# A change to a kernel

A Trainium2 kernel in raw Bass. Each change is traced through the code before it is run; then its result is given, and at the end why.

## The inputs

From the reference program:

~~~python
kernel_name = 'mk_adj_preln_d1_adj_r2_53883b'
_drawn_inputs = setup_inputs
def setup_inputs(seed: int=0):
    np.random.seed(seed)
    _w = jnp.asarray
    def _rec_inputs():
        import jax
        import jax.numpy as jnp
        _gk = jax.random.key(seed)
        x = 8.953e-05 + 1 * jax.random.normal(jax.random.fold_in(_gk, 1), (5000, 64), jnp.float32)
        _w = (1.0 + jnp.arange(5000, dtype=jnp.float32)) ** (-0.5)
        _w = _w / _w.mean()
        _pij = jnp.clip(0.0032 * _w[:, None] * _w[None, :], 0.0, 1.0)
        _a = jax.random.uniform(jax.random.fold_in(_gk, 2), (5000, 5000)) < _pij
        _a = jnp.logical_or(_a, jnp.eye(5000, dtype=bool))
        _af = _a.astype(jnp.float32)
        _af = _af * jax.random.uniform(jax.random.fold_in(_gk, 3), (5000, 5000), jnp.float32, 0.05, 1)
        adj = _af
        return (x, adj)
    x, adj = _rec_inputs()
    def _L0_gnn_setup():
        import jax, jax.numpy as jnp
        import numpy as np
        N = 5000
        F = 64
        H = 64
        EPS = 1e-07
        key = jax.random.key(seed)
        k1, k2, k3, k4, k5 = jax.random.split(key, 5)
        x = jax.random.normal(k1, (N, F), dtype=jnp.float32)
        adj_matrix = jax.random.uniform(k2, (N, N), dtype=jnp.float32)
        num_neighbors = jax.random.uniform(k3, (N,), dtype=jnp.float32)
        fc_w = jax.random.normal(k4, (H, 2 * F), dtype=jnp.float32) / np.sqrt(2 * F)
        fc_b = jax.random.normal(k5, (H,), dtype=jnp.float32) * 0.01
        return {'x': x, 'adj_matrix': adj_matrix, 'num_neighbors': num_neighbors, 'fc_w': fc_w, 'fc_b': fc_b}
    _L0_gnn_all = _L0_gnn_setup()
    _L0_gnn_in = {k: v for k, v in _L0_gnn_all.items() if k in ('num_neighbors', 'fc_w', 'fc_b')}
    del _L0_gnn_all
    return {'x': x, 'adj': adj, 'L0_gnn_num_neighbors': _L0_gnn_in['num_neighbors'], 'L0_gnn_fc_w': _L0_gnn_in['fc_w'], 'L0_gnn_fc_b': _L0_gnn_in['fc_b']}
def setup_inputs(seed=0):
    import zlib
    import numpy as np
    out = dict(_drawn_inputs(seed))
    spreads = {}
    factors = {}
    for name, (base, spread) in spreads.items():
        noise = np.random.default_rng([zlib.crc32(name.encode()), seed]).standard_normal(out[name].shape)
        drawn = base * np.exp(spread * noise) if base else spread * noise
        out[name] = jnp.asarray(drawn.astype(out[name].dtype))
    for name, factor in factors.items():
        out[name] = (out[name] * factor).astype(out[name].dtype)
    return out
~~~

## The kernel

This version passes the check below.

~~~python
from contextlib import ExitStack
import numpy as np
import concourse.bass as bass
from concourse import mybir
ALU = mybir.AluOpType
ACT = mybir.ActivationFunctionType
F32 = mybir.dt.float32
F32R = mybir.dt.float32r
AX_X = mybir.AxisListType.X
P = 128
BANK = 512
BANK_TILES = BANK // P
RAW = 6
SPLITS = RAW - 1
HALVES = 3
PEEL = 9
ROUND = 8
LN_EPS = 1e-5
DIV_EPS = 1e-7
def gnn_layer(nc, x, adj_t, num_neighbors, fc_t, fc_b, out):
    N, F = x.shape
    CH = N // P
    REM = N - CH * P
    TILES = CH + 1
    assert 0 < REM <= 32 and TILES % ROUND == 0 and (CH - PEEL) % RAW == 0 and 2 * F == P
    GROUPS = [(0, 16, 0), (16, 16, 4), (32, 8, 2)]
    G = len(GROUPS)
    assert sum(g[1] for g in GROUPS) == TILES
    WIDE = GROUPS[0][1] * P
    LOOPS = (CH - PEEL) // RAW
    SELF_AT = 2
    FINISH_AT = (5, 8)
    def cols(g):
        t0, tiles, _ = GROUPS[g]
        return t0 * P, min(N, (t0 + tiles) * P) - t0 * P
    def banks(g):
        w = cols(g)[1]
        return [(GROUPS[g][2] + b, b * BANK, min(BANK, w - b * BANK)) for b in range(-(-w // BANK))]
    def split_index(q, s):
        return q * SPLITS + s
    def half_slot(s):
        return s % HALVES
    def half_slot_free(n, s):
        last = [s - d for d in range(1, RAW + 1) if (s - d) % RAW != SPLITS and half_slot((s - d) % RAW) == half_slot(s)][0]
        return n + (last - s) + 1
    with ExitStack() as ctx:
        def sb(name, shape, dt=F32):
            return ctx.enter_context(nc.sbuf_tensor(name, shape, dt))
        def sem(name):
            return ctx.enter_context(nc.semaphore(name))
        raw = [sb(f"raw{s}", [P, WIDE]) for s in range(RAW)]
        hi = [sb(f"hi{s}", [P, WIDE], F32R) for s in range(HALVES)]
        lo = [sb(f"lo{s}", [P, WIDE], F32R) for s in range(HALVES)]
        adj_rem = sb("adj_rem", [REM, WIDE])
        x_sb = sb("x_sb", [P, TILES, F])
        h_sb = sb("h_sb", [P, TILES, F])
        square = sb("square", [P, TILES, F])
        self_sb = sb("self_sb", [P, TILES, F])
        h_parts = sb("h_parts", [P, TILES, 2, F], F32R)
        w_split = [sb(f"w_split{s}", [P, 2 * F], F32R) for s in range(SPLITS)]
        w_plain = sb("w_plain", [P, 2 * F])
        w_rem = sb("w_rem", [REM, 2 * F])
        ht = [sb(f"ht{i}", [F + 1, ROUND * P]) for i in range(2)]
        sums = sb("sums", [P, WIDE])
        prod = sb("prod", [P, ROUND * F])
        w_self = sb("w_self", [F + 1, F])
        w_nbr = sb("w_nbr", [2 * F, F])
        nn = sb("nn", [P, TILES])
        rnn = sb("rnn", [P, TILES])
        ident = sb("ident", [P, P])
        mean = sb("mean", [P, TILES])
        var = sb("var", [P, TILES])
        std = sb("std", [P, TILES])
        rstd = sb("rstd", [P, TILES])
        psum = [ctx.enter_context(nc.psum_tensor(f"bank{b}", [P, BANK], F32)) for b in range(8)]
        T_BANKS, S_BANK, Y_BANK = (2, 3), 0, [1, 1, 0, 1, 0]
        x_cleared = sem("x_cleared")
        x_loaded = [sem("x_loaded_first"), sem("x_loaded_rest")]
        nn_cleared = sem("nn_cleared")
        nn_loaded = sem("nn_loaded")
        weights_loaded = sem("weights_loaded")
        raw_loaded = [sem(f"raw_loaded{s}") for s in range(RAW)]
        rem_loaded = sem("rem_loaded")
        ln_dve = sem("ln_dve")
        ln_act = sem("ln_act")
        ident_cleared = sem("ident_cleared")
        ident_ready = sem("ident_ready")
        ones_ready = sem("ones_ready")
        h_hi_done = sem("h_hi_done")
        h_lo_done = sem("h_lo_done")
        plain_cleared = sem("plain_cleared")
        rem_ready = sem("rem_ready")
        staged = sem("staged")
        hi_done = sem("hi_done")
        lo_done = sem("lo_done")
        pe_done = sem("pe_done")
        rem_done = sem("rem_done")
        ht_transposed = sem("ht_transposed")
        ht_copied = sem("ht_copied")
        self_summed = sem("self_summed")
        self_copied = sem("self_copied")
        sums_copied = sem("sums_copied")
        y_ready = sem("y_ready")
        combine = sem("combine")
        out_ready = sem("out_ready")
        stored = sem("stored")
        rnn_chain = sem("rnn_chain")
        table_loaded = sem("table_loaded")
        LN_OPS = 8
        PARTS = [(0, ROUND), (ROUND, TILES)]
        x_main = x[0:CH * P, :].rearrange("(p t) f -> p t f", t=CH)
        nn_main = num_neighbors[0:CH * P].rearrange("(p t) -> p t", t=CH)
        nn_rem = num_neighbors[CH * P:N].rearrange("(p t) -> p t", t=1)
        out_main = out[0:CH * P, :].rearrange("(p t) f -> p t f", t=CH)
        bias_row = fc_b.rearrange("(a f) -> a f", a=1)
        def bcast(v):
            return v.unsqueeze(2).to_broadcast([P, v.shape[1], F])
        def steps(eng, g, step, between=None):
            for c in range(PEEL):
                n = g * CH + c
                step(c, n, n // RAW, n % RAW)
                if between is not None:
                    between(c)
            with eng.Fori(0, LOOPS) as it:
                for j in range(RAW):
                    c0 = PEEL + j
                    n0 = g * CH + c0
                    step(it * RAW + c0, it * RAW + n0, it + n0 // RAW, n0 % RAW)
        def started(n, back):
            return not isinstance(n, int) or n >= back
        block = ctx.enter_context(nc.Block())
        @block.sync
        def _(sp):
            def load(g):
                c0, w = cols(g)
                def step(c, n, q, s):
                    if started(n, RAW):
                        if s < SPLITS:
                            sp.wait_ge(lo_done, split_index(q - 1, s) + 1)
                        else:
                            sp.wait_ge(pe_done, n - RAW + 1)
                    k0 = c * P
                    sp.dma_start(raw[s][:, 0:w], adj_t[bass.ds(k0, P), c0:c0 + w]).then_inc(raw_loaded[s], 16)
                return step
            def load_rem(g):
                c0, w = cols(g)
                if g:
                    sp.wait_ge(rem_done, g)
                sp.dma_start(adj_rem[:, 0:w], adj_t[CH * P:N, c0:c0 + w]).then_inc(rem_loaded, 16)
            def store(t0, t1):
                n_rows = min(t1, CH) - t0
                sp.dma_start(out_main[:, t0:t0 + n_rows, :], self_sb[:, t0:t0 + n_rows, :]).then_inc(stored, 16)
            sp.dma_start(x_sb[:, 0:ROUND, :], x_main[:, 0:ROUND, :]).then_inc(x_loaded[0], 16)
            sp.dma_start(x_sb[:, ROUND:CH, :], x_main[:, ROUND:CH, :]).then_inc(x_loaded[1], 16)
            sp.wait_ge(x_cleared, 1)
            sp.dma_start(x_sb[0:REM, CH, :], x[CH * P:N, :]).then_inc(x_loaded[1], 16)
            for g in range(G):
                steps(sp, g, load(g), lambda c, g=g: load_rem(g) if c == PEEL - 1 else None)
                if g:
                    t0, tiles, _ = GROUPS[g - 1]
                    sp.wait_ge(out_ready, (t0 + tiles) // ROUND)
                    store(t0, t0 + tiles)
            t0, tiles, _ = GROUPS[G - 1]
            sp.wait_ge(out_ready, TILES // ROUND)
            store(t0, t0 + tiles)
            sp.dma_start(out[CH * P:N, :], self_sb[0:REM, CH, :]).then_inc(stored, 16)
            sp.wait_ge(stored, 16 * (G + 1))
        @block.gpsimd
        def _(pool):
            nc.gpsimd.memset(ident[:], 0.0).then_inc(ident_cleared, 1)
            pool.wait_ge(ident_cleared, 1)
            nc.gpsimd.affine_select(out=ident[:], in_=ident[:], compare_op=ALU.not_equal, fill=1.0, base=0,
                                    pattern=[[-1, P]], channel_multiplier=1).then_inc(ident_ready, 1)
            pool.wait_ge(plain_cleared, 2)
            pool.wait_ge(h_hi_done, 1)
            pool.wait_ge(h_lo_done, 1)
            def step(c, n, q, s):
                if started(n, RAW):
                    pool.wait_ge(pe_done, n - RAW + 1)
                if s < SPLITS:
                    nc.gpsimd.tensor_copy(w_split[s][:].rearrange("p (a b f) -> p a b f", a=1, b=2),
                                          h_parts[:, bass.ds(c, 1), :, :]).then_inc(staged, 1)
                else:
                    nc.gpsimd.tensor_copy(w_plain[:, 0:F].rearrange("p (a f) -> p a f", a=1),
                                          h_sb[:, bass.ds(c, 1), :]).then_inc(staged, 1)
            def rest_of_h(c):
                if c == ROUND - 1:
                    pool.wait_ge(h_hi_done, 2)
                    pool.wait_ge(h_lo_done, 2)
                    nc.gpsimd.tensor_copy(w_rem[:, 0:F], h_sb[0:REM, CH, :]).then_inc(rem_ready, 1)
            for g in range(G):
                steps(pool, g, step, rest_of_h if g == 0 else None)
        @block.scalar
        def _(act):
            act.wait_ge(nn_cleared, 1)
            nc.scalar.activation(std[:, 0:1], nn[:, 0:1], ACT.Sqrt).then_inc(table_loaded, 1)
            act.wait_ge(table_loaded, 1)
            act.dma_start(nn[:, 0:CH], nn_main).then_inc(nn_loaded, 16)
            act.dma_start(nn[0:REM, CH:TILES], nn_rem).then_inc(nn_loaded, 16)
            act.dma_start(w_self[0:F, :], fc_t[0:F, :]).then_inc(weights_loaded, 16)
            act.dma_start(w_self[F:F + 1, :], bias_row).then_inc(weights_loaded, 16)
            act.dma_start(w_nbr[0:F, :], fc_t[F:2 * F, :]).then_inc(weights_loaded, 16)
            act.dma_start(w_nbr[F:2 * F, :], fc_t[F:2 * F, :]).then_inc(weights_loaded, 16)
            def high(g):
                w = cols(g)[1]
                def step(c, n, q, s):
                    if s == SPLITS:
                        return
                    act.wait_ge(raw_loaded[s], 16 * q + 16)
                    free = half_slot_free(n, s)
                    if not isinstance(free, int) or free > 0:
                        act.wait_ge(pe_done, free)
                    nc.scalar.activation(hi[half_slot(s)][:, 0:w], raw[s][:, 0:w], ACT.Copy).then_inc(hi_done, 1)
                return step
            def ln_square(part):
                t0, t1 = PARTS[part]
                act.wait_ge(ln_dve, LN_OPS * part + 3)
                nc.scalar.activation(square[:, t0:t1, :], h_sb[:, t0:t1, :], ACT.Square).then_inc(ln_act, 1)
            def ln_std(part):
                t0, t1 = PARTS[part]
                act.wait_ge(ln_dve, LN_OPS * part + 5)
                nc.scalar.activation(std[:, t0:t1], var[:, t0:t1], ACT.Sqrt).then_inc(ln_act, 1)
            def split_h(part):
                t0, t1 = PARTS[part]
                act.wait_ge(ln_dve, LN_OPS * (part + 1))
                nc.scalar.activation(h_parts[:, t0:t1, 0, :], h_sb[:, t0:t1, :], ACT.Copy).then_inc(h_hi_done, 1)
            def copy_ht(r):
                for i, b in enumerate(T_BANKS):
                    act.wait_ge(ht_transposed, 2 * r + i + 1)
                    if r >= 2 and i == 0:
                        act.wait_ge(self_summed, r - 1)
                    nc.scalar.activation(ht[r % 2][0:F, i * BANK:(i + 1) * BANK], psum[b][0:F, :],
                                         ACT.Copy).then_inc(ht_copied, 1)
            def copy_sums(g):
                act.wait_ge(rem_done, g + 1)
                if g:
                    act.wait_ge(y_ready, (GROUPS[g - 1][0] + GROUPS[g - 1][1]) // ROUND)
                for b, c0, w in banks(g):
                    nc.scalar.activation(sums[:, c0:c0 + w], psum[b][:, 0:w], ACT.Copy).then_inc(sums_copied, 1)
            ln_square(0)
            ln_std(0)
            split_h(0)
            for g in range(G):
                def between(c, g=g):
                    if g == 0 and 1 <= c <= 3:
                        (ln_square, ln_std, split_h)[c - 1](1)
                    if g == 1 and SELF_AT <= c < SELF_AT + TILES // ROUND:
                        copy_ht(c - SELF_AT)
                    if g and c == 1:
                        copy_sums(g - 1)
                steps(act, g, high(g), between)
            copy_sums(G - 1)
        @block.vector
        def _(dve):
            nc.vector.memset(x_sb[:, CH, :], 0.0).then_inc(x_cleared, 1)
            nc.vector.memset(nn[:], 1.0).then_inc(nn_cleared, 1)
            for i in range(2):
                nc.vector.memset(ht[i][F:F + 1, :], 1.0).then_inc(ones_ready, 1)
            nc.vector.memset(w_plain[:], 0.0).then_inc(plain_cleared, 1)
            nc.vector.memset(w_rem[:], 0.0).then_inc(plain_cleared, 1)
            def low(g):
                w = cols(g)[1]
                def step(c, n, q, s):
                    if s == SPLITS:
                        return
                    dve.wait_ge(hi_done, split_index(q, s) + 1)
                    i = half_slot(s)
                    nc.vector.tensor_tensor(lo[i][:, 0:w], raw[s][:, 0:w], hi[i][:, 0:w].bitcast(F32),
                                            ALU.subtract).then_inc(lo_done, 1)
                return step
            def invert_neighbors():
                dve.wait_ge(nn_loaded, 32)
                nc.vector.tensor_scalar(nn[:], nn[:], DIV_EPS, None, ALU.add).then_inc(rnn_chain, 1)
                dve.wait_ge(rnn_chain, 1)
                nc.vector.reciprocal(rnn[:], nn[:]).then_inc(rnn_chain, 1)
            def center(part):
                t0, t1 = PARTS[part]
                if part:
                    dve.wait_ge(x_loaded[1], 32)
                else:
                    dve.wait_ge(x_loaded[0], 16)
                nc.vector.tensor_reduce(mean[:, t0:t1], x_sb[:, t0:t1, :], AX_X, ALU.add).then_inc(ln_dve, 1)
                dve.wait_ge(ln_dve, LN_OPS * part + 1)
                nc.vector.tensor_scalar(mean[:, t0:t1], mean[:, t0:t1], 1.0 / F, None, ALU.mult).then_inc(ln_dve, 1)
                dve.wait_ge(ln_dve, LN_OPS * part + 2)
                nc.vector.tensor_tensor(h_sb[:, t0:t1, :], x_sb[:, t0:t1, :], bcast(mean[:, t0:t1]),
                                        ALU.subtract).then_inc(ln_dve, 1)
            def variance(part):
                t0, t1 = PARTS[part]
                dve.wait_ge(ln_act, 2 * part + 1)
                nc.vector.tensor_reduce(var[:, t0:t1], square[:, t0:t1, :], AX_X, ALU.add).then_inc(ln_dve, 1)
                dve.wait_ge(ln_dve, LN_OPS * part + 4)
                nc.vector.tensor_scalar(var[:, t0:t1], var[:, t0:t1], 1.0 / F, LN_EPS, ALU.mult,
                                        ALU.add).then_inc(ln_dve, 1)
            def normalize(part):
                t0, t1 = PARTS[part]
                dve.wait_ge(ln_act, 2 * part + 2)
                nc.vector.reciprocal(rstd[:, t0:t1], std[:, t0:t1]).then_inc(ln_dve, 1)
                dve.wait_ge(ln_dve, LN_OPS * part + 6)
                nc.vector.tensor_tensor(h_sb[:, t0:t1, :], h_sb[:, t0:t1, :], bcast(rstd[:, t0:t1]),
                                        ALU.mult).then_inc(ln_dve, 1)
                dve.wait_ge(ln_dve, LN_OPS * part + 7)
                nc.vector.tensor_scalar(h_sb[:, t0:t1, :], h_sb[:, t0:t1, :], 0.0, None, ALU.max).then_inc(ln_dve, 1)
            def low_h(part):
                t0, t1 = PARTS[part]
                dve.wait_ge(h_hi_done, part + 1)
                nc.vector.tensor_tensor(h_parts[:, t0:t1, 1, :], h_sb[:, t0:t1, :],
                                        h_parts[:, t0:t1, 0, :].bitcast(F32), ALU.subtract).then_inc(h_lo_done, 1)
            def copy_self(r):
                dve.wait_ge(self_summed, r + 1)
                nc.vector.tensor_copy(self_sb[:, r * ROUND:(r + 1) * ROUND, :],
                                      psum[S_BANK][:].rearrange("p (t f) -> p t f", f=F)).then_inc(self_copied, 1)
            def finish(r):
                t = slice(r * ROUND, (r + 1) * ROUND)
                p3 = prod[:].rearrange("p (t f) -> p t f", f=F)
                dve.wait_ge(y_ready, r + 1)
                if r == 0:
                    dve.wait_ge(rnn_chain, 2)
                nc.vector.tensor_tensor(p3, psum[Y_BANK[r]][:].rearrange("p (t f) -> p t f", f=F),
                                        bcast(rnn[:, t]), ALU.mult).then_inc(combine, 1)
                dve.wait_ge(combine, 2 * r + 1)
                dve.wait_ge(self_copied, r + 1)
                nc.vector.tensor_tensor(self_sb[:, t, :], p3, self_sb[:, t, :], ALU.add).then_inc(combine, 1)
                dve.wait_ge(combine, 2 * r + 2)
                nc.vector.scalar_tensor_tensor(self_sb[:, t, :], self_sb[:, t, :], 0.0, x_sb[:, t, :],
                                               ALU.max, ALU.add).then_inc(out_ready, 1)
            center(0)
            variance(0)
            normalize(0)
            low_h(0)
            for g in range(G):
                def between(c, g=g):
                    if g == 0 and c <= 3:
                        (center, variance, normalize, low_h)[c](1)
                    if g == 0 and c == PEEL - 1:
                        invert_neighbors()
                    if g == 1 and SELF_AT < c <= SELF_AT + TILES // ROUND:
                        copy_self(c - SELF_AT - 1)
                    if g and c in FINISH_AT:
                        finish(GROUPS[g - 1][0] // ROUND + FINISH_AT.index(c))
                steps(dve, g, low(g), between)
            finish(GROUPS[G - 1][0] // ROUND)
        @block.tensor
        def _(pe):
            def transpose_h(r):
                if r:
                    pe.wait_ge(ht_copied, 2 * r)
                else:
                    pe.wait_ge(sums_copied, len(banks(0)))
                for i in range(ROUND):
                    t = r * ROUND + i
                    b = T_BANKS[i // BANK_TILES]
                    last = nc.tensor.transpose(psum[b][0:F, (i % BANK_TILES) * P:(i % BANK_TILES + 1) * P],
                                               h_sb[:, t, :], ident[:])
                    if i % BANK_TILES == BANK_TILES - 1:
                        last.then_inc(ht_transposed, 1)
            def self_part(r):
                pe.wait_ge(ht_copied, 2 * (r + 1))
                if r:
                    pe.wait_ge(self_copied, r)
                for i in range(ROUND):
                    last = nc.tensor.matmul(psum[S_BANK][:, i * F:(i + 1) * F],
                                            ht[r % 2][:, i * P:(i + 1) * P], w_self[:], start=True, stop=True)
                last.then_inc(self_summed, 1)
            def neighbor_part(r, g):
                i0 = r * ROUND - GROUPS[g][0]
                before = sum(len(banks(k)) for k in range(g))
                pe.wait_ge(sums_copied, before + min(len(banks(g)), -(-(i0 + ROUND) // BANK_TILES)))
                users = [k for k in range(r) if Y_BANK[k] == Y_BANK[r]]
                if users:
                    pe.wait_ge(combine, 2 * users[-1] + 1)
                for i in range(ROUND):
                    last = nc.tensor.matmul(psum[Y_BANK[r]][:, i * F:(i + 1) * F],
                                            sums[:, (i0 + i) * P:(i0 + i + 1) * P], w_nbr[:], start=True, stop=True)
                last.then_inc(y_ready, 1)
            def remainder(g):
                pe.wait_ge(rem_loaded, 16 * (g + 1))
                for b, c0, w in banks(g):
                    last = nc.tensor.matmul(psum[b][:, 0:w], w_rem[:], adj_rem[:, c0:c0 + w], start=False, stop=True)
                last.then_inc(rem_done, 1)
            def multiply(g):
                def step(c, n, q, s):
                    first = isinstance(c, int) and c == 0
                    pe.wait_ge(staged, n + 1)
                    if s < SPLITS:
                        i = half_slot(s)
                        pe.wait_ge(hi_done, split_index(q, s) + 1)
                        for b, c0, w in banks(g):
                            nc.tensor.matmul(psum[b][:, 0:w], w_split[s][:], hi[i][:, c0:c0 + w],
                                             start=first, stop=False)
                        pe.wait_ge(lo_done, split_index(q, s) + 1)
                        for b, c0, w in banks(g):
                            last = nc.tensor.matmul(psum[b][:, 0:w], w_split[s][:], lo[i][:, c0:c0 + w],
                                                    start=False, stop=False)
                    else:
                        pe.wait_ge(raw_loaded[s], 16 * q + 16)
                        for b, c0, w in banks(g):
                            last = nc.tensor.matmul(psum[b][:, 0:w], w_plain[:], raw[s][:, c0:c0 + w],
                                                    start=first, stop=False)
                    last.then_inc(pe_done, 1)
                return step
            for g in range(G):
                if g == 2:
                    pe.wait_ge(ht_copied, 2 * (TILES // ROUND))
                def between(c, g=g):
                    if g == 1 and SELF_AT < c <= SELF_AT + TILES // ROUND:
                        self_part(c - SELF_AT - 1)
                    if g == 1 and SELF_AT <= c < SELF_AT + TILES // ROUND:
                        transpose_h(c - SELF_AT)
                    if g and c + 1 in FINISH_AT:
                        neighbor_part(GROUPS[g - 1][0] // ROUND + FINISH_AT.index(c + 1), g - 1)
                steps(pe, g, multiply(g), between)
                if g == 0:
                    pe.wait_ge(rem_ready, 1)
                    pe.wait_ge(ident_ready, 1)
                    pe.wait_ge(ones_ready, 2)
                    pe.wait_ge(weights_loaded, 64)
                remainder(g)
            neighbor_part(GROUPS[G - 1][0] // ROUND, G - 1)
def kernel(x, adj, L0_gnn_num_neighbors, L0_gnn_fc_w, L0_gnn_fc_b):
    import concourse.bacc as _bacc
    from concourse.bass_utils import run_bass_kernel_spmd as _run
    x = np.ascontiguousarray(x)
    n, f = x.shape
    whole = n // P * P
    order = np.concatenate([np.arange(whole).reshape(P, whole // P).T.ravel(), np.arange(whole, n)])
    arrays = {
        "x": x,
        "adj_t": np.ascontiguousarray(np.asarray(adj)[order][:, order].T),
        "num_neighbors": np.ascontiguousarray(L0_gnn_num_neighbors),
        "fc_t": np.ascontiguousarray(np.asarray(L0_gnn_fc_w).T),
        "fc_b": np.ascontiguousarray(L0_gnn_fc_b),
    }
    nc = _bacc.Bacc("TRN2", target_bir_lowering=False, num_devices=1)
    args = [nc.dram_tensor(k, v.shape, mybir.dt.from_np(v.dtype), kind="ExternalInput").ap() for k, v in arrays.items()]
    out = nc.dram_tensor("out", (n, f), F32, kind="ExternalOutput").ap()
    gnn_layer(nc, *args, out)
    r = _run(nc, [arrays], core_ids=[0])
    return r.results[0]["out"]
~~~

## The check

Each version is built for the chip and then run in the instruction-level simulator with its race detector on. The run must end, and the outputs must be finite and agree with the reference within bounds. A version can fail by a data race, a semaphore race, a deadlock, NaN or inf, wrong values, a read of memory that it has not written, or a refusal by the build. The simulator fills memory that was never written with NaN and refuses most reads of bytes that still belong to an earlier tile. The race detector takes semaphore waits and drains, with what follows from them, as order. Queue order serves between TensorE's matmuls and transposes, except in the row-tile case below; on another engine it does not order a compute instruction's write after an earlier compute instruction's read, whatever the distance. It also counts as data races, when nothing orders them, two engines on one PSUM bank and 32-partition quadrant, reads included; two matmuls from different row tiles of one tiling mode into one bank and quadrant; and two Pool instructions in which different Q7 cores both read or both write the same 16 partitions, the cores being counted from each operand's start partition. A wait on an engine's compute instruction covers its earlier compute instructions. Most reads of SBUF or PSUM bytes last written under another tensor's name are refused, padding included.

## Change 1, to the kernel above

~~~diff
--- before.py
+++ after.py
@@ -13,7 +13,7 @@
 RAW = 6
 SPLITS = RAW - 1
 HALVES = 3
-PEEL = 9
+PEEL = (9, 15, 9)
 ROUND = 8
 LN_EPS = 1e-5
 DIV_EPS = 1e-7
@@ -22,14 +22,19 @@
     CH = N // P
     REM = N - CH * P
     TILES = CH + 1
-    assert 0 < REM <= 32 and TILES % ROUND == 0 and (CH - PEEL) % RAW == 0 and 2 * F == P
+    assert 0 < REM <= 32 and TILES % ROUND == 0 and all((CH - k) % RAW == 0 for k in PEEL) and 2 * F == P
     GROUPS = [(0, 16, 0), (16, 16, 4), (32, 8, 2)]
     G = len(GROUPS)
     assert sum(g[1] for g in GROUPS) == TILES
     WIDE = GROUPS[0][1] * P
-    LOOPS = (CH - PEEL) // RAW
-    SELF_AT = 2
-    FINISH_AT = (5, 8)
+    ROUNDS = TILES // ROUND
+    SUMS_AT = HALVES - 1
+    TRANSPOSE_AT = {2 + 2 * r: r for r in range(ROUNDS)}
+    HT_AT = {c + HALVES: r for c, r in TRANSPOSE_AT.items()}
+    SELF_AT = {c + 2: r for c, r in TRANSPOSE_AT.items()}
+    SELF_OUT_AT = {c + HALVES: r for c, r in SELF_AT.items()}
+    NEIGHBOR_AT = [{}, {2: 0, 6: 1}, {2: 2, 3: 3}]
+    FINISH_AT = [{c + HALVES: r for c, r in k.items()} for k in NEIGHBOR_AT]
     def cols(g):
         t0, tiles, _ = GROUPS[g]
         return t0 * P, min(N, (t0 + tiles) * P) - t0 * P
@@ -116,14 +121,14 @@
         def bcast(v):
             return v.unsqueeze(2).to_broadcast([P, v.shape[1], F])
         def steps(eng, g, step, between=None):
-            for c in range(PEEL):
+            for c in range(PEEL[g]):
                 n = g * CH + c
                 step(c, n, n // RAW, n % RAW)
                 if between is not None:
                     between(c)
-            with eng.Fori(0, LOOPS) as it:
+            with eng.Fori(0, (CH - PEEL[g]) // RAW) as it:
                 for j in range(RAW):
-                    c0 = PEEL + j
+                    c0 = PEEL[g] + j
                     n0 = g * CH + c0
                     step(it * RAW + c0, it * RAW + n0, it + n0 // RAW, n0 % RAW)
         def started(n, back):
@@ -155,7 +160,7 @@
             sp.wait_ge(x_cleared, 1)
             sp.dma_start(x_sb[0:REM, CH, :], x[CH * P:N, :]).then_inc(x_loaded[1], 16)
             for g in range(G):
-                steps(sp, g, load(g), lambda c, g=g: load_rem(g) if c == PEEL - 1 else None)
+                steps(sp, g, load(g), lambda c, g=g: load_rem(g) if c == PEEL[g] - 1 else None)
                 if g:
                     t0, tiles, _ = GROUPS[g - 1]
                     sp.wait_ge(out_ready, (t0 + tiles) // ROUND)
@@ -244,10 +249,10 @@
                 def between(c, g=g):
                     if g == 0 and 1 <= c <= 3:
                         (ln_square, ln_std, split_h)[c - 1](1)
-                    if g == 1 and SELF_AT <= c < SELF_AT + TILES // ROUND:
-                        copy_ht(c - SELF_AT)
-                    if g and c == 1:
+                    if g and c == SUMS_AT:
                         copy_sums(g - 1)
+                    if g == 1 and c in HT_AT:
+                        copy_ht(HT_AT[c])
                 steps(act, g, high(g), between)
             copy_sums(G - 1)
         @block.vector
@@ -332,12 +337,12 @@
                 def between(c, g=g):
                     if g == 0 and c <= 3:
                         (center, variance, normalize, low_h)[c](1)
-                    if g == 0 and c == PEEL - 1:
+                    if g == 0 and c == PEEL[g] - 1:
                         invert_neighbors()
-                    if g == 1 and SELF_AT < c <= SELF_AT + TILES // ROUND:
-                        copy_self(c - SELF_AT - 1)
-                    if g and c in FINISH_AT:
-                        finish(GROUPS[g - 1][0] // ROUND + FINISH_AT.index(c))
+                    if g == 1 and c in SELF_OUT_AT:
+                        copy_self(SELF_OUT_AT[c])
+                    if c in FINISH_AT[g]:
+                        finish(FINISH_AT[g][c])
                 steps(dve, g, low(g), between)
             finish(GROUPS[G - 1][0] // ROUND)
         @block.tensor
@@ -403,12 +408,12 @@
                 if g == 2:
                     pe.wait_ge(ht_copied, 2 * (TILES // ROUND))
                 def between(c, g=g):
-                    if g == 1 and SELF_AT < c <= SELF_AT + TILES // ROUND:
-                        self_part(c - SELF_AT - 1)
-                    if g == 1 and SELF_AT <= c < SELF_AT + TILES // ROUND:
-                        transpose_h(c - SELF_AT)
-                    if g and c + 1 in FINISH_AT:
-                        neighbor_part(GROUPS[g - 1][0] // ROUND + FINISH_AT.index(c + 1), g - 1)
+                    if g == 1 and c in SELF_AT:
+                        self_part(SELF_AT[c])
+                    if g == 1 and c in TRANSPOSE_AT:
+                        transpose_h(TRANSPOSE_AT[c])
+                    if c in NEIGHBOR_AT[g]:
+                        neighbor_part(NEIGHBOR_AT[g][c], g - 1)
                 steps(pe, g, multiply(g), between)
                 if g == 0:
                     pe.wait_ge(rem_ready, 1)
~~~

### Trace

1. The diff, hunk by hunk.
- `PEEL = (9, 15, 9)` replaces the single 9; the assert now tests each entry.
- `ROUNDS`, `SUMS_AT` and the tables `TRANSPOSE_AT`, `HT_AT`, `SELF_AT`, `SELF_OUT_AT`, `NEIGHBOR_AT`, `FINISH_AT` replace the scalar `SELF_AT` and the tuple `FINISH_AT`. They place the accesses to banks 0 to 3, `ht`, `sums` and `self_sb`.
- `steps` takes its peel and its loop count per group; all five engines use it.
- SP: `load_rem` is placed at `PEEL[g] - 1`.
- ACT: `copy_sums` moves from c=1 to `SUMS_AT`, and `copy_ht` follows `HT_AT`.
- DVE: `invert_neighbors` at `PEEL[g] - 1`, `copy_self` by `SELF_OUT_AT`, `finish` by `FINISH_AT[g]`.
- PE: `self_part`, `transpose_h` and `neighbor_part` follow their dicts.

2. Shapes and peels. N=5000 gives CH=39, REM=8, TILES=40, ROUNDS=5. (39-9)=30 and (39-15)=24 are both divisible by 6, so the assert holds and the loops make 5, 4 and 5 trips. In group 1 the loop starts at c0=15, n0=54, q=9, s=0; its last trip, it=3, j=5, gives c=38. Every engine uses the same split, so n, q and s stay consistent. The peel hunk closes with `c0 = PEEL[g] + j`.

3. The tables as numbers.
- `SUMS_AT` = 2.
- `TRANSPOSE_AT` = {2:0, 4:1, 6:2, 8:3, 10:4}.
- `HT_AT` = {5:0, 7:1, 9:2, 11:3, 13:4}.
- `SELF_AT` = {4:0, 6:1, 8:2, 10:3, 12:4}.
- `SELF_OUT_AT` = {7:0, 9:1, 11:2, 13:3, 15:4}.
- `FINISH_AT` = [{}, {5:0, 9:1}, {5:2, 6:3}].
Group 1 peels c = 0 to 14.

4. SP. `load_rem(1)` now comes after c=14 instead of c=8, and waits `rem_done` 1. PE's `remainder(1)` comes after the whole of group 1, so the later load is still in time. Nothing here hangs.

5. ACT and PE at c=2 of group 1. Does moving `copy_sums(0)` to c=2 block PE? PE at c=2 has n=41, s=5, which needs `raw_loaded[5]` and `staged` only; then `transpose_h(0)` waits `sums_copied` 4. ACT at c=2 returns from `high` at once (s==SPLITS) and runs `copy_sums(0)`, which waits `rem_done` 1, given at the end of group 0. Four copies follow and PE proceeds. The transposes write banks 2 and 3 after all four banks were read, so no bank is shared unordered.

6. `neighbor_part(0)` at c=2 waits `sums_copied` >= min(4, 2), already met. It writes bank 1 (`Y_BANK[0]`=1), whose ACT read is covered by the wait for 4 just before. It increments `y_ready` to 1.

7. ACT going on to c=5. At c=3, n=42, s=0: slots give last = s-3, so `pe_done` 40. At c=4, n=43, s=1: `pe_done` 41. At c=5, n=44, s=2: d=3 lands on 5, which is excluded, so d=6 and `pe_done` 39. PE has finished n=41 before c=3, so ACT reaches c=5 and runs `copy_ht(0)`, which needs `ht_transposed` 1 and 2, both issued at c=2. `ht_copied` becomes 2.

8. PE at c=4: after n=43, `self_part(0)` waits `ht_copied` 2, which ACT gives as in step 7. It writes bank 0, already evacuated, and sets `self_summed` to 1. `transpose_h(1)` then waits `ht_copied` 2 as well. PE comes to c=5, n=44, whose hi and lo are supplied by ACT and DVE at their c=5 steps. No stall so far.

9. DVE in group 1, written in program order. `low` steps c=0 to 5 run (c=2 is the plain step). After c=5 `between(5)` asks: is 5 in `SELF_OUT_AT`? No, the first key is 7. Is 5 in `FINISH_AT[1]`? Yes, so `finish(0)` is issued. Its lines:
- `dve.wait_ge(y_ready, r + 1)`: 1, met by step 6.
- `dve.wait_ge(rnn_chain, 2)`: met by `invert_neighbors` in group 0 at c=8.
- the product, with `combine` to 1.
- `dve.wait_ge(self_copied, r + 1)`: needs 1.

10. Who increments `self_copied`? Only `copy_self`, through `.then_inc(self_copied, 1)`, and that runs on DVE. `copy_self(0)` sits at c=7, after `finish(0)` at c=5 in the same stream. Before the change it sat at c=3 with `finish(0)` at c=5. The wait therefore stands in front of its own only producer: DVE stops there for ever.

11. What follows from it. PE at c=6 (n=45, s=3) waits `lo_done` for a split that DVE never makes. ACT and SP then run out of slots, and Pool waits `pe_done`. All engines stop; the run cannot end.

12. A second place, the last `SELF_OUT_AT` key. Key 15 lies outside `range(15)`, and the loop calls no `between`. So `copy_self(4)` is never emitted and `self_copied` could end at 4 at most. The final `finish(4)` waits 5. That would hang too, even if step 10 were absent.

13. Remaining places. `finish(1)` at c=9 needs `self_copied` 2, from `copy_self(1)` at c=9, issued just before it in `between`; that order is right. In group 2, `neighbor_part(2)` and `(3)` at c=2 and 3 use banks 0 and 1; `users` wait on `combine` 1 for r=3, and r=2 has no earlier user of bank 0 in `Y_BANK`. Bank 0 is also `S_BANK`, and its last reader `copy_self(4)` is the missing one, so no read there is left to collide. These lie beyond the stop in any case.

14. Could a race be met before the stop? Bank 1: PE writes, DVE reads after `y_ready`. Bank 0: ACT reads, then `self_part(0)` writes behind `sums_copied` 4, no DVE read yet. Banks 2 and 3: PE, ACT, then PE under `ht_copied` 2. Banks 4 to 7 belong to the group 1 accumulation. `ht[0]` is written by ACT once and read by PE behind `ht_copied`. All are ordered by semaphores.

15. Weighing. The self-wait of DVE in `finish(0)` is certain on every schedule and is met first; the missing `copy_self(4)` is a second certain hang behind it. The forecast is a deadlock in group 1, shortly after c=5.

Verdict before the run: it deadlocks (chance of passing: 2 in 100).

### Result

The version deadlocked.

~~~text
DeadlockException: Deadlock detected!
simulate(): machine quiescent with 25 timeline(s) still parked — deadlock:
  core 0 I-1116: parked on SemWait { wait: SyncWait { sync_type: semaphore, id: 130, ant_name: Some("self_copied"), wait_mode: sem_ge_imm, wait_value: Some(1), wait_reg: None }, receive_overhead_ns: 7 }
  core 0 I-1564: parked on SemWait { wait: SyncWait { sync_type: semaphore, id: 124, ant_name: Some("lo_done"), wait_mode: sem_ge_imm, wait_value: Some(39), wait_reg: None }, receive_overhead_ns: 29 }
[cut]
~~~

## Trying a fix

Steps 10 and 12 found it. `self_copied` 1 is DVE's wait in `finish(0)`; `lo_done` 39 is PE's at n=45, as step 11 says. Group 1 neighbor keys 4 and 8 put `finish(0)` at c=7, behind `copy_self(0)`; peel 21 emits `copy_self(4)` at c=15.

~~~diff
--- before.py
+++ after.py
@@ -14,5 +14,5 @@
 SPLITS = RAW - 1
 HALVES = 3
-PEEL = (9, 15, 9)
+PEEL = (9, 21, 9)
 ROUND = 8
 LN_EPS = 1e-5
@@ -34,5 +34,5 @@
     SELF_AT = {c + 2: r for c, r in TRANSPOSE_AT.items()}
     SELF_OUT_AT = {c + HALVES: r for c, r in SELF_AT.items()}
-    NEIGHBOR_AT = [{}, {2: 0, 6: 1}, {2: 2, 3: 3}]
+    NEIGHBOR_AT = [{}, {4: 0, 8: 1}, {2: 2, 3: 3}]
     FINISH_AT = [{c + HALVES: r for c, r in k.items()} for k in NEIGHBOR_AT]
     def cols(g):
~~~

At c=7 and c=11 DVE issues `copy_self` before `finish`, and all five copies are emitted. Peel 21 leaves 18 chunks, three trips, starting at n=60, s=0. PE at c=8 needs `combine` 1, given at c=7. Group 2 reuses bank 0 only after `lo_done` waits that cover `copy_self(4)`. `sums` stays guarded by `y_ready` 2. The risk is a stall cycle around c=6 to 13 or a hidden race behind the first stop; the recount shows none. Chance of passing: 91 in 100.

The patched version passed the check.

The pass confirms the two edits together; neither was run alone, and the patched version was not run on a chip. It cures both faults. The price is six more peeled chunks in group 1 and two later neighbor rounds. In the try, "`lo_done` 39 is PE's at n=45" is unproven: SP's load of n=51 waits for 39 too. An assert that every key lies below `PEEL[g]` is still absent.

## Why change 1 failed

In one engine's stream, a wait must not stand in front of the only instruction that can satisfy it. A key outside the peeled range also issues nothing, so its count never comes. In the first kernel `copy_self(0)` at c=3 stood before `finish(0)` at c=5, and all five copies ended by c=7, inside the peel of 9.

The rule comes from the code's order and the Trainium skill's strict FIFO for VectorE, so a chip would hang as well.

The trace in hindsight. Step 10 decided it, and the parked `self_copied` wait of 1 confirms it.

Step 7 is false in "PE has finished n=41 before c=3": no wait requires that. `pe_done` 40 at c=3 covers n=39, and 41 at c=4 covers n=40.

Step 13 is false in "`users` wait on `combine` 1 for r=3": the last user of bank 1 is round 1, so the wait is 2*1+1 = 3.

Step 12's missing `copy_self(4)` is right by the code, but no run showed it: the failing run stops earlier, and the patched version mends both places at once. Neither false step touches the cause.

To carry over. When a change reschedules helper calls through tables of trip numbers, list for each engine the order of every wait and its only increment, and check that every key falls inside the peeled range.
